# A change to a kernel

A Trainium2 kernel in raw Bass. Each change is traced through the code before it is run; then its result is given, and at the end why.

## The inputs

The reference program's inputs, by name, type and shape:

~~~text
x: float32 [6250, 256]
src: int32 [106250]
dst: int32 [106250]
L0_gnn_Wq1: float32 [64, 256]
L0_gnn_bq1: float32 [64]
L0_gnn_Wk1: float32 [64, 256]
L0_gnn_bk1: float32 [64]
L0_gnn_Wv1: float32 [64, 256]
L0_gnn_bv1: float32 [64]
L0_gnn_Ws1: float32 [64, 256]
L0_gnn_bs1: float32 [64]
L0_gnn_Wq2: float32 [64, 64]
L0_gnn_bq2: float32 [64]
L0_gnn_Wk2: float32 [64, 64]
L0_gnn_bk2: float32 [64]
L0_gnn_Wv2: float32 [64, 64]
L0_gnn_bv2: float32 [64]
L0_gnn_Ws2: float32 [64, 64]
L0_gnn_bs2: float32 [64]
L0_gnn_Wo: float32 [256, 64]
L0_gnn_bo: float32 [256]
L0_ffn_Wr: float32 [256, 8]
L0_ffn_br: float32 [8]
L0_ffn_W1: float32 [8, 256, 256]
L0_ffn_b1: float32 [8, 256]
L0_ffn_g1: float32 [8, 256]
L0_ffn_be1: float32 [8, 256]
L0_ffn_m1: float32 [8, 256]
L0_ffn_v1: float32 [8, 256]
L0_ffn_W2: float32 [8, 256, 256]
L0_ffn_b2: float32 [8, 256]
L0_ffn_g2: float32 [8, 256]
L0_ffn_be2: float32 [8, 256]
L0_ffn_m2: float32 [8, 256]
L0_ffn_v2: float32 [8, 256]
L0_ffn_Wo: float32 [8, 256, 256]
L0_ffn_bo: float32 [8, 256]
~~~

## The kernel

This version passes the check below. Parts that the changes do not touch are left out, as marked.

~~~python
from contextlib import ExitStack
import numpy as np
import concourse.bass as bass
from concourse import mybir
F32 = mybir.dt.float32
F32R = mybir.dt.float32r
BF16 = mybir.dt.bfloat16
I32 = mybir.dt.int32
ALU = mybir.AluOpType
ACT = mybir.ActivationFunctionType
AX = mybir.AxisListType
ts = bass.ts
P = 128
N, E, D = 6250, 106250, 256
HEADS, CH = 4, 16
HC = HEADS * CH
EXPERTS, HID = 8, 256
# ... lines 18 to 22 left out
GROUP = 7
# ... lines 24 to 42 left out
GTOK = GROUP * P
# ... lines 44 to 48 left out
class Steps:
    def __init__(self, eng, done, at=0):
        self.eng, self.done, self.at = eng, done, at
    def __call__(self, instruction):
        self.at = self.at + 1
        instruction.then_inc(self.done, 1)
        self.eng.wait_ge(self.done, self.at)
def build(nc, d):
# ... lines 57 to 65 left out
    with ExitStack() as whole:
        def keep(name, shape, dt=F32):
# ... lines 68 to 109 left out
        with ExitStack() as phase:
            def sb(name, shape, dt=F32):
                return phase.enter_context(nc.sbuf_tensor(name, shape, dt))
            def pb(name):
                return phase.enter_context(nc.psum_tensor(name, [P, 512], F32))
            def sem(name):
                return whole.enter_context(nc.semaphore(name))
# ... lines 117 to 146 left out
            x_in, w_in, edges_in, samples_in, cut_in = (sem(n) for n in (
                "x_in", "w_in", "edges_in", "samples_in", "cut_in"))
            zeroed, filled, constants, numbered, made = (sem(n) for n in (
                "zeroed", "filled", "constants", "numbered", "made"))
            chunk_in = [sem(f"chunk_in{g}") for g in range(NG)]
            chunk_wanted, chunk_ready, started, shifted = (sem(n) for n in (
                "chunk_wanted", "chunk_ready", "started", "shifted"))
            dve_step, stats_done, aggregated, rooted, eps_set = (sem(n) for n in (
                "dve_step", "stats_done", "aggregated", "rooted", "eps_set"))
            rows_ready, masks_made, masks_out = sem("rows_ready"), sem("masks_made"), sem("masks_out")
            xhat_ready, turned, xT_ready, product, projected = (sem(n) for n in (
                "xhat_ready", "turned", "xT_ready", "product", "projected"))
            stored, scattered, cut_got, cut_done = (sem(n) for n in ("stored", "scattered", "cut_got", "cut_done"))
            block = phase.enter_context(nc.Block())
            @block.sync
            def _(sp):
                sp.dma_start(samples_i[:, :], d["samples"].partition_broadcast(P)).then_inc(samples_in, 16)
                sp.dma_start(x_sb[:, :, :], d["x"].rearrange("(i p) c -> p i c", p=P)).then_inc(x_in, 16)
                sp.dma_start(w1t[:, :, :], d["proj1_w"].rearrange("(k p) c -> p k c", p=P)).then_inc(w_in, 16)
                sp.dma_start(b1[:, :], d["proj1_b"].partition_broadcast(P)).then_inc(w_in, 16)
# ... lines 167 to 206 left out
            def _(act):
                act.wait_ge(zeroed, 1)
                fill = qz_t.rearrange("(p r) c -> p (r c)", p=P).rearrange("p (m k n) -> m p k n", m=4, k=8)
                for m in range(4):
                    act.dma_start(fill[m], zeros[:, :].unsqueeze(1).to_broadcast([P, 8, EP * HC // P // 32])).then_inc(filled, 16)
                act.wait_ge(eps_set, 1)
                act.wait_ge(aggregated, 1)
                act.activation(rstd[:, :], mv[:, :, 1], ACT.Sqrt, bias=eps[:, 0:1]).then_inc(rooted, 1)
# ... lines 215 to 249 left out
            def _(dve):
# ... lines 251 to 268 left out
                dve.wait_ge(x_in, 16)
                with dve.Fori(0, NG) as g:
                    for u in range(GROUP):
                        ins = dve.bn_stats(stat[:, ts(GROUP * g + u, 1), :].rearrange("p i c -> p (i c)"), x_sb[:, GROUP * g + u, :])
                    ins.then_inc(stats_done, 1)
                dve.wait_ge(stats_done, NG)
                step_norm = Steps(dve, stats_done, NG)
                layer_norm_moments(step_norm, mv[:, :, 0], mv[:, :, 1], stat)
                dve.sem_inc(aggregated, 1)
                dve.wait_ge(rooted, 1)
# ... lines 279 to 304 left out
                def group(g):
                    for k in range(GROUP + 2):
# ... lines 307 to 311 left out
                        if k >= 2:
                            t = GROUP * g + k - 2
                            dve.wait_ge(product, t + 1)
                            dve.tensor_tensor(proj[:, t, :], psP[(k - 2) % 2][:, 0:PROJ], b1[:, :],
                                              ALU.add).then_inc(projected, 1)
# ... lines 317 to 330 left out
        def edge_phase(layer):
            with ExitStack() as phase:
                def sb(name, shape, dt=F32):
                    return phase.enter_context(nc.sbuf_tensor(f"{name}_{layer}", shape, dt))
# ... lines 335 to 386 left out
                def _(sp):
                    def body(i):
                        for u in range(U):
# ... lines 390 to 395 left out
                            for s in range(STREAMS):
                                sp.dma_start(mask[HC * s:HC * (s + 1), u, :, :].rearrange("p m c -> p (m c)"),
                                             mask_t[s, b - BLOCKS * layer].partition_broadcast(HC)).then_inc(mask_in[u], 16)
# ... lines 399 to 451 left out
                def _(dve):
# ... lines 453 to 463 left out
                    def hold_q(b, u, i):
# ... lines 465 to 468 left out
                        dve.tensor_tensor_scan(held_q[:, h, :], mask[:, u, 0, :], qT[h][:, :],
                                               held_q[:, 1 - h, STEP - 1:STEP], ALU.mult, ALU.add).then_inc(q_held, 1)
# ... lines 471 to 473 left out
                    def maximum(b, u, i):
# ... lines 475 to 481 left out
                        dve.tensor_tensor_scan(now, mask[:, u, 1, :], logit[:, :], last,
                                               ALU.add, ALU.max).then_inc(top_ready, 1)
# ... lines 484 to 489 left out
                        dve.tensor_tensor(gap[:, h, 1, :], gap[:, h, 1, :], mask[:, u, 1, :], ALU.add).then_inc(gaps_ready, 1)
                    def sums(b, u, i):
# ... lines 492 to 497 left out
                        dve.tensor_tensor_scan(run_d[:, u, :], ex[:, h, 1, :], ex[:, h, 0, :],
                                               run_d[:, (u - 1) % U, STEP - 1:STEP], ALU.mult, ALU.add).then_inc(d_summed, 1)
                        dve.wait_ge(weighted, b + 1)
                        wait_past(dve, v_summed, b)
                        dve.tensor_tensor_scan(run_v[:, u, :], ex[:, h, 1, :], wv[:, h, :],
                                               run_v[:, (u - 1) % U, STEP - 1:STEP], ALU.mult, ALU.add).then_inc(v_summed, 1)
# ... lines 504 to 532 left out
        def node_phase():
            with ExitStack() as phase:
                def sb(name, shape, dt=F32):
                    return phase.enter_context(nc.sbuf_tensor(f"{name}_n", shape, dt))
                def pb(name):
                    return phase.enter_context(nc.psum_tensor(f"{name}_n", [P, 512], F32))
                def sem(name):
                    return whole.enter_context(nc.semaphore(f"{name}_n"))
# ... lines 541 to 552 left out
                hT = sb("hT", [HC, 2, P])
# ... lines 554 to 557 left out
                fin_in = [sem(f"fin_in{g}") for g in range(NG)]
                w_in, cut_in, fins, weights_wanted, weights_ready, comb = (sem(n) for n in (
                    "w_in", "cut_in", "fins", "weights_wanted", "weights_ready", "comb"))
                combined, hs_ready, turned, hT_ready, product, projected = (sem(n) for n in (
                    "combined", "hs_ready", "turned", "hT_ready", "product", "projected"))
                stored, scattered, cut_got, cut_done = (sem(n) for n in ("stored", "scattered", "cut_got", "cut_done"))
                skipped = sem("skipped")
                block = phase.enter_context(nc.Block())
                @block.sync
                def _(sp):
                    sp.dma_start(cut[:, :], sum_t[2 * (HALF - 1)].partition_broadcast(P)).then_inc(cut_in, 16)
                    sp.dma_start(w_sb[:, :], d["proj2_w"]).then_inc(w_in, 16)
                    sp.dma_start(b_sb[:, :], d["proj2_b"].partition_broadcast(P)).then_inc(w_in, 16)
# ... lines 571 to 584 left out
                def _(pe):
                    pe.wait_ge(w_in, 16 * 2)
                    def group(g):
                        for k in range(G + 1):
# ... lines 589 to 594 left out
                            if k >= 1:
# ... lines 596 to 599 left out
                                pe.matmul(psP[u % 2][:, 0:D], hT[:, u % 2, :], w_sb[:, :],
# ... lines 601 to 603 left out
                def _(act):
# ... lines 605 to 608 left out
                    def group(g):
                        act.wait_ge(combined, g + 1)
                        for k in range(G):
# ... lines 612 to 616 left out
                                act.activation(hT[:, k % 2, :], psT[k % 2][0:HC, 0:P], ACT.Copy).then_inc(hT_ready, 1)
                    each_group(act, group)
                @block.vector
                def _(dve):
                    dve.wait_ge(cut_in, 16)
                    dve.wait_ge(w_in, 16 * 2)
                    COMB = 14
# ... lines 624 to 627 left out
                    with dve.Fori(0, NG) as g:
                        step = Steps(dve, comb, COMB * g)
                        of = ts(g, G)
                        dve.wait_ge(fins, g + 1)
                        step(dve.tensor_tensor(mb[:, :, :], span_bias[:, of].unsqueeze(2).to_broadcast(all4),
                                               cut[:, MAX:MAX + HEADS].unsqueeze(1).to_broadcast(all4), ALU.add))
# ... lines 634 to 639 left out
                        step(dve.tensor_tensor(part[:, :, :], cut[:, DEN:DEN + HEADS].unsqueeze(1).to_broadcast(all4),
                                               wx[:, :, 1, :], ALU.mult))
                        step(dve.scalar_tensor_tensor(den[:, :, :].rearrange("p i h -> p (i h)"), den[:, :, :].rearrange("p i h -> p (i h)"),
                                                      DEN_EPS, part[:, :, :].rearrange("p i h -> p (i h)"), ALU.add, ALU.add))
                        step(dve.reciprocal(den[:, :, :], den[:, :, :]))
                        step(dve.tensor_tensor(den[:, :, :], den[:, :, :], present[:, of].unsqueeze(2).to_broadcast(all4), ALU.mult))
                        step(dve.tensor_tensor(wx[:, :, :, :], wx[:, :, :, :], den[:, :, :].unsqueeze(2).to_broadcast([P, G, 2, HEADS]), ALU.mult))
                        step(dve.tensor_tensor(by_head(h[:, of, :]), by_head(fin[:, of, 0:HC]),
                                               wx[:, :, 0, :].unsqueeze(3).to_broadcast(all64), ALU.mult))
                        step(dve.tensor_tensor(by_head(ov[:, :, :]), wx[:, :, 1, :].unsqueeze(3).to_broadcast(all64),
                                               cut[:, 0:HC].rearrange("p (h c) -> p h c", c=CH).unsqueeze(1).to_broadcast(all64), ALU.mult))
                        step(dve.tensor_tensor(h[:, of, :], h[:, of, :], ov[:, :, :], ALU.add))
                        step(dve.tensor_tensor(ov[:, :, :], h[:, of, :], proj[:, of, S0:S0 + HC], ALU.add))
                        dve.tensor_scalar(h[:, of, :], ov[:, :, :], 0.0, None, ALU.max).then_inc(combined, 1)
                    with dve.Fori(0, NG) as g:
                        for k in range(G):
                            t = G * g + k
                            dve.wait_ge(product, t + 1)
                            dve.tensor_tensor(proj[:, t, 0:S0], psP[k % 2][:, 0:S0], b_sb[:, 0:S0], ALU.add).then_inc(projected, 1)
                            dve.tensor_tensor(skip[:, t, :], psP[k % 2][:, S0:PROJ], b_sb[:, S0:PROJ], ALU.add).then_inc(skipped, 1)
        def expert_phase():
            with ExitStack() as phase:
                def sb(name, shape, dt=F32):
                    return phase.enter_context(nc.sbuf_tensor(f"{name}_x", shape, dt))
                def pb(name):
                    return phase.enter_context(nc.psum_tensor(f"{name}_x", [P, 512], F32))
                def sem(name):
                    return whole.enter_context(nc.semaphore(f"{name}_x"))
# ... lines 668 to 673 left out
                wt = sb("wt", [P, G, 2, HEADS])
                wx = sb("wx", [P, G, 2, HEADS])
                den = sb("den", [P, G, HEADS])
# ... lines 677 to 685 stand in the diff
                mv = sb("mv", [P, G, 2])
                rstd = sb("rstd", [P, G])
                y_hi = sb("y_hi", [P, KC, GTOK], F32R)
                y_lo = sb("y_lo", [P, KC, GTOK], F32R)
# ... lines 690 to 695 left out
                gT = sb("gT", [EXPERTS, GTOK])
                bo8 = sb("bo8", [EXPERTS, D])
# ... lines 698 to 702 left out
                hid_hi = [sb(f"hid_hi{n}", [P, LH, GTOK], F32R) for n in range(2)]
                hid_lo = [sb(f"hid_lo{n}", [P, LH, GTOK], F32R) for n in range(2)]
                total = sb("total", [P, G, D])
                psH = [pb(f"psH{i}") for i in range(4)]
                psO = [pb(f"psO{i}") for i in range(2)]
                psA = [pb(f"psA{i}") for i in range(2)]
                consts_in, bn_in, bn_eps_set, bn_rooted, bn_step, folded, wr_split = (sem(n) for n in (
# ... lines 710 to 719 stand in the diff
                block = phase.enter_context(nc.Block())
                TURN_H, PROJECT, TURN_Y = 0, 2, 6
                ROUTE, TURN_GATE, BIAS = 10, 11, 13
                USES = 17
                def bank_of(use):
                    return psA[use % 2]
                def reads_before(p, use):
                    return (9 if use % 2 == 0 else 8) * p + use // 2
                def wait_free(pe, p, use):
                    count = reads_before(p, use)
                    if not isinstance(count, int) or count >= 1:
                        pe.wait_ge(bank_read[use % 2], count)
                def wait_read(eng, p, use):
                    eng.wait_ge(bank_read[use % 2], reads_before(p, use) + 1)
                def wait_in_bank(eng, p, use):
                    eng.wait_ge(in_bank, USES * p + use + 1)
                def pairs(use_of_kind):
                    return slice(2 * use_of_kind, min(2 * use_of_kind + 2, G))
                QUADS = (slice(0, 4), slice(4, G))
# ... lines 739 to 741 left out
                OUTS = EXPERTS * G
                FREE_RELUED, FREE_PARTED, FREE_OUT, FREE_ADDED = 2 * 4, 4, G, 2
# ... lines 744 to 750 left out
                    if (e, n) in pieces:
                        pieces[e, n]()
                @block.sync
# ... lines 754 to 760 stand in the diff
                        sp.dma_start(to, name).then_inc(consts_in, 16)
                    with sp.Fori(0, NG) as g:
                        sp.wait_ge(added, FREE_ADDED + OUTS * (g + 1))
# ... lines 764 to 767 left out
                def _(pool):
                    features = d["x"].rearrange("(i p) c -> p i c", p=P)
                    for p in range(NG):
# ... lines 771 to 776 left out
                        if p >= 1:
                            pool.wait_ge(added, FREE_ADDED + OUTS * (p - 1) + G)
                        pool.dma_start(x[:, :, :], features[:, G * p:G * (p + 1), :]).then_inc(x_in, 16)
                    pool.wait_ge(x_in, 16 * NG)
# ... lines 781 to 787 stand in the diff
                            for n, tiles in enumerate(QUADS):
                                wait_free(pe, p, TURN_H + n)
                                for k, u in enumerate(range(tiles.start, tiles.stop)):
                                    ins = pe.matmul(bank_of(TURN_H + n)[0:HC, P * k:P * (k + 1)], h[:, u, :], identity[:, :],
                                                    start=True, stop=True)
                                ins.then_inc(in_bank, 1)
                        def project(uses):
                            def go():
                                wait_read(pe, p, TURN_H)
                                wait_read(pe, p, TURN_H + 1)
                                for n in uses:
                                    wait_free(pe, p, PROJECT + n)
                                    for k, u in enumerate(range(pairs(n).start, pairs(n).stop)):
                                        ins = pe.matmul(bank_of(PROJECT + n)[:, D * k:D * (k + 1)], hT[:, P * u:P * (u + 1)], wo[:, :],
                                                        start=True, stop=True)
                                    ins.then_inc(in_bank, 1)
                            return go
                        def turn_y(uses):
                            def go():
                                pe.wait_ge(y_ready, p + 1)
                                for n in uses:
                                    wait_free(pe, p, TURN_Y + n)
                                    for k, u in enumerate(range(pairs(n).start, pairs(n).stop)):
                                        for c in range(KC):
                                            at = 2 * P * c + P * k
# ... lines 813 to 819 stand in the diff
                        pe.matmul(out, a_hi, b_hi, start=first, stop=False)
                        pe.matmul(out, a_hi, b_lo, start=False, stop=False)
                        return pe.matmul(out, a_lo, b_hi, start=False, stop=last)
                    def experts(g, pieces):
                        def hidden(e, layer):
                            n0 = place[e, layer]
                            for m in range(LH):
                                for half in range(2):
                                    n, of = n0 + 2 * m + half, slice(HTOK * half, HTOK * (half + 1))
# ... lines 829 to 831 left out
                                    for c in range(KC):
                                        hi, lo = (y_hi, y_lo) if layer == 0 else (hid_hi[0], hid_lo[0])
                                        w_at = slice(HID * c + P * m, HID * c + P * (m + 1))
# ... lines 835 to 838 left out
                        def outputs(e):
                            pe.wait_ge(parted, FREE_PARTED + PER * g + place[e, 1] + 4)
                            for u in range(G):
                                n, of = G * e + u, slice(P * u, P * (u + 1))
                                pe.wait_ge(added, OUTS * g + n + 1)
                                for c in range(KC):
                                    w_at = slice(HID * c, HID * (c + 1))
                                    ins = product(psO[n % 2][:, 0:D], c == 0, c == KC - 1,
# ... lines 847 to 849 left out
                        def route():
                            wait_free(pe, g, ROUTE)
                            for u in range(G):
                                of = slice(P * u, P * (u + 1))
                                for c in range(KC):
                                    ins = product(bank_of(ROUTE)[:, EXPERTS * u:EXPERTS * (u + 1)], c == 0, c == KC - 1,
                                                  (y_hi[:, c, of], y_lo[:, c, of]), (wr_hi[:, c, :], wr_lo[:, c, :]))
                            ins.then_inc(in_bank, 1)
                        def turn_gate():
                            pe.wait_ge(gate_ready, g + 1)
                            for n, tiles in enumerate(QUADS):
                                wait_free(pe, g, TURN_GATE + n)
                                for k, u in enumerate(range(tiles.start, tiles.stop)):
                                    ins = pe.transpose(bank_of(TURN_GATE + n)[0:EXPERTS, P * k:P * (k + 1)], gate[:, u, :], identity[:, :])
                                ins.then_inc(in_bank, 1)
                        def biases(uses):
                            wait_read(pe, g, TURN_GATE)
                            wait_read(pe, g, TURN_GATE + 1)
                            for n in uses:
                                wait_free(pe, g, BIAS + n)
                                for k, u in enumerate(range(pairs(n).start, pairs(n).stop)):
                                    ins = pe.matmul(bank_of(BIAS + n)[:, D * k:D * (k + 1)], gT[:, P * u:P * (u + 1)], bo8[:, :],
                                                    start=True, stop=True)
                                ins.then_inc(in_bank, 1)
                        wait_read(pe, g, TURN_Y + 2)
                        wait_read(pe, g, TURN_Y + 3)
                        hidden(0, 0)
                        route()
# ... lines 878 to 893 stand in the diff
                def _(act):
                    act.sem_inc(relued, FREE_RELUED)
                    act.wait_ge(bn_eps_set, 1)
                    act.wait_ge(bn_in, 16)
                    act.activation(scale[:, :, :], bn[:, :, 4, :], ACT.Sqrt, bias=bn_eps[:, 0:1]).then_inc(bn_rooted, 1)
                    def before(p):
                        def merge_weights():
                            act.wait_ge(weights_wanted, p + 1)
                            act.activation(wx[:, :, :, :].rearrange("p i m h -> p (i m h)"),
                                           wt[:, :, :, :].rearrange("p i m h -> p (i m h)"), ACT.Exp).then_inc(weights_ready, 1)
# ... lines 904 to 916 stand in the diff
                        def high_y(uses):
                            def go():
                                for n in uses:
                                    wait_in_bank(act, p, TURN_Y + n)
                                    width = P * (pairs(n).stop - pairs(n).start)
                                    at = P * pairs(n).start
                                    act.activation(y_hi[:, :, at:at + width],
# ... lines 924 to 930 stand in the diff
                            for m in range(LH):
                                for half in range(2):
                                    n, of = place[e, layer] + 2 * m + half, slice(HTOK * half, HTOK * (half + 1))
                                    act.wait_ge(formed, PER * g + n + 1)
                                    act.wait_ge(parted, PER * g + n + 1)
                                    if layer == 1 and m == 0 and half == 0:
                                        act.wait_ge(out_formed, OUTS * g + G * e + G)
                                    at = LH * e + m
                                    for to in (full[:, n % 4, :], hid_hi[layer][:, m, of]):
                                        act.activation(to, psH[n % 4][:, 0:HTOK], ACT.Relu, bias=offset[:, layer, at:at + 1],
                                                       scale=scale[:, layer, at:at + 1]).then_inc(relued, 1)
                        def exponentials():
                            act.wait_ge(gap_ready, g + 1)
                            act.activation(gate[:, :, :].rearrange("p i e -> p (i e)"),
                                           gate[:, :, :].rearrange("p i e -> p (i e)"), ACT.Exp).then_inc(exp_ready, 1)
                        def take_gate():
                            for n, tiles in enumerate(QUADS):
                                wait_in_bank(act, g, TURN_GATE + n)
                                act.activation(gT[:, P * tiles.start:P * tiles.stop],
# ... lines 950 to 964 stand in the diff
                @block.vector
# ... lines 966 to 971 stand in the diff
                    step(dve.reciprocal(scale[:, :, :], scale[:, :, :]))
                    step(dve.tensor_tensor(scale[:, :, :], scale[:, :, :], bn[:, :, 1, :], ALU.mult))
                    step(dve.tensor_tensor(offset[:, :, :], bn[:, :, 0, :], bn[:, :, 3, :], ALU.subtract))
# ... lines 975 to 981 stand in the diff
                    all4 = [P, G, HEADS]
                    all64 = [P, G, HEADS, CH]
                    every = [P, G, EXPERTS]
                    COMB, NORM, SMAX = 14, 8, 5
                    def by_head(a):
                        return a.rearrange("p i (h c) -> p i h c", c=CH)
                    def before(p):
                        of = ts(p, G)
                        def distances():
                            step = Steps(dve, comb, COMB * p)
                            dve.wait_ge(fin_in, 16 * G * (p + 1))
                            step(dve.tensor_tensor(mb[:, :, :], span_bias[:, of].unsqueeze(2).to_broadcast(all4),
                                                   cut[:, MAX:MAX + HEADS].unsqueeze(1).to_broadcast(all4), ALU.add))
                            step(dve.tensor_tensor(mm[:, :, :], mb[:, :, :], fin[:, :, MAX:MAX + HEADS], ALU.max))
                            step(dve.tensor_tensor(wt[:, :, 0, :], fin[:, :, MAX:MAX + HEADS], mm[:, :, :], ALU.subtract))
                            step(dve.tensor_tensor(wt[:, :, 1, :], mb[:, :, :], mm[:, :, :], ALU.subtract))
                            dve.sem_inc(weights_wanted, 1)
                        def sum_parts():
                            step = Steps(dve, comb, COMB * p + 4)
                            dve.wait_ge(weights_ready, p + 1)
                            step(dve.tensor_tensor(den[:, :, :], fin[:, :, DEN:DEN + HEADS], wx[:, :, 0, :], ALU.mult))
                            step(dve.tensor_tensor(part[:, :, :], cut[:, DEN:DEN + HEADS].unsqueeze(1).to_broadcast(all4),
                                                   wx[:, :, 1, :], ALU.mult))
                            step(dve.scalar_tensor_tensor(den[:, :, :].rearrange("p i h -> p (i h)"), den[:, :, :].rearrange("p i h -> p (i h)"),
                                                          DEN_EPS, part[:, :, :].rearrange("p i h -> p (i h)"), ALU.add, ALU.add))
                            step(dve.reciprocal(den[:, :, :], den[:, :, :]))
                            step(dve.tensor_tensor(den[:, :, :], den[:, :, :], present[:, of].unsqueeze(2).to_broadcast(all4), ALU.mult))
                            step(dve.tensor_tensor(wx[:, :, :, :], wx[:, :, :, :], den[:, :, :].unsqueeze(2).to_broadcast([P, G, 2, HEADS]), ALU.mult))
                            step(dve.tensor_tensor(by_head(h[:, :, :]), by_head(fin[:, :, 0:HC]),
                                                   wx[:, :, 0, :].unsqueeze(3).to_broadcast(all64), ALU.mult))
                            step(dve.tensor_tensor(by_head(ov[:, :, :]), wx[:, :, 1, :].unsqueeze(3).to_broadcast(all64),
                                                   cut[:, 0:HC].rearrange("p (h c) -> p h c", c=CH).unsqueeze(1).to_broadcast(all64), ALU.mult))
                        def finish():
                            step = Steps(dve, comb, COMB * p + 12)
# ... lines 1016 to 1036 stand in the diff
                        def moments():
                            dve.wait_ge(stats_done, p + 1)
                            layer_norm_moments(Steps(dve, norm, NORM * p), mv[:, :, 0], mv[:, :, 1], stat)
                            dve.sem_inc(aggregated, 1)
                        def normalise():
                            dve.wait_ge(rooted, p + 1)
                            Steps(dve, norm, NORM * p + 7)(dve.reciprocal(rstd[:, :], rstd[:, :]))
                            for u in range(G):
                                ins = dve.tensor_scalar(y[:, u, :], x[:, u, :], mv[:, u, 0:1], rstd[:, u:u + 1], ALU.subtract, ALU.mult)
                            ins.then_inc(y_ready, 1)
                        def low_y(uses):
                            def go():
                                for n in uses:
                                    dve.wait_ge(y_high, 4 * p + n + 1)
                                    width = P * (pairs(n).stop - pairs(n).start)
                                    at = P * pairs(n).start
                                    dve.tensor_tensor(y_lo[:, :, at:at + width],
# ... lines 1054 to 1062 stand in the diff
                                for half in range(2):
                                    n, of = place[e, layer] + 2 * m + half, slice(HTOK * half, HTOK * (half + 1))
# ... lines 1065 to 1072 stand in the diff
                            dve.sem_inc(bank_read[ROUTE % 2], 1)
# ... lines 1074 to 1079 stand in the diff
                            dve.tensor_tensor(gate[:, :, :], gate[:, :, :], red[:, :].unsqueeze(2).to_broadcast(every), ALU.mult).then_inc(gate_ready, 1)
                        def add_biases(e, uses):
                            dve.wait_ge(added, FREE_ADDED + OUTS * g + G * e)
                            for n in uses:
                                tiles = pairs(n)
                                wait_in_bank(dve, g, BIAS + n)
                                dve.tensor_tensor(total[:, tiles, :], total[:, tiles, :],
                                                  bank_of(BIAS + n)[:, 0:(tiles.stop - tiles.start) * D].rearrange("p (u c) -> p u c", c=D),
                                                  ALU.add).then_inc(bias_added, 1)
                            dve.wait_ge(bias_added, 4 * g + uses[-1] + 1)
                            for n in uses:
                                dve.sem_inc(bank_read[(BIAS + n) % 2], 1)
                        def add_outputs(e):
# ... lines 1093 to 1095 left out
                            for u in range(G):
                                n = G * e + u
                                so_far = x if e == 0 else total
                                dve.wait_ge(out_formed, FREE_OUT + OUTS * g + n + 1)
                                if e >= 1:
                                    dve.wait_ge(added, FREE_ADDED + OUTS * g + n - G + 1)
# ... lines 1102 to 1119 stand in the diff
        node_phase()
        first.close()
        pieces = [P, len(EXPERT_LAYERS) * EXPERTS, KC * HID]
        w_hi = whole.enter_context(nc.sbuf_tensor("expert_w_hi", pieces, F32R))
# ... lines 1124 to 1126 left out
def kernel(**inputs):
    import concourse.bacc as bacc
    from concourse.bass_utils import run_bass_kernel_spmd
    a = {k: np.asarray(v) for k, v in inputs.items()}
    g, f = "L0_gnn_", "L0_ffn_"
    def side_by_side(kind, n):
        q, k, v, skip = (a[f"{g}{kind}{z}{n}"].T for z in "qkvs")
        pairs = np.stack([k, v], axis=-1).reshape(*k.shape[:-1], 2 * HC)
        return np.ascontiguousarray(np.concatenate([q, pairs, skip], axis=-1))
    x = np.zeros((NP, D), np.float32)
    x[:N] = a["x"]
    src = np.zeros(EP, np.int32)
    src[:E] = a["src"]
    dst = np.full(EP, N, np.int32)
    dst[:E] = a["dst"]
    arrays = {
        "x": x,
        "src": np.ascontiguousarray(src.reshape(STREAMS, BLOCKS, TPB, P).transpose(1, 3, 2, 0).reshape(BLOCKS, P, TPB * STREAMS)),
        "dst": dst,
        "prev": np.concatenate([np.full(1, -1, np.int32), dst[:-1]]),
        "samples": np.ascontiguousarray(dst[:E:SCOLS]),
        "edge_rows": dst[:E].reshape(SROWS, SCOLS).copy(),
# ... lines 1149 to 1155 stand in the diff
        "bo8": a[f + "bo"],
        "bn": np.ascontiguousarray(np.stack([[a[f"{f}{k}{n}"] for k in ("b", "g", "be", "m", "v")] for n in (1, 2)])
                                   .reshape(2, 5, EXPERTS * HID // P, P).transpose(3, 0, 1, 2)),
# ... lines 1159 to 1161 left out
    for name, v in arrays.items():
        d[name] = nc.dram_tensor(f"in_{name}", v.shape, mybir.dt.from_np(v.dtype), kind="ExternalInput").ap()
        feed[f"in_{name}"] = v
    d["out"] = nc.dram_tensor("out", (NP, D), F32, kind="ExternalOutput").ap()
# ... lines 1166 to 1168 left out
~~~

## The check

Each version is built for the chip and then run in the instruction-level simulator with its race detector on. The run must end, and the outputs must be finite and agree with the reference within bounds. A version can fail by a data race, a semaphore race, a deadlock, NaN or inf, wrong values, a read of memory that it has not written, or a refusal by the build. The simulator fills memory that was never written with NaN and refuses most reads of bytes that still belong to an earlier tile. The race detector takes semaphore waits and drains, with what follows from them, as order. Queue order serves between TensorE's matmuls and transposes, except in the row-tile case below; on another engine it does not order a compute instruction's write after an earlier compute instruction's read, whatever the distance. It also counts as data races, when nothing orders them, two engines on one PSUM bank and 32-partition quadrant, reads included; two matmuls from different row tiles of one tiling mode into one bank and quadrant; and two Pool instructions in which different Q7 cores both read or both write the same 16 partitions, the cores being counted from each operand's start partition. A wait on an engine's compute instruction covers its earlier compute instructions. Most reads of SBUF or PSUM bytes last written under another tensor's name are refused, padding included.

## Change 1, to the kernel above

~~~diff
--- before.py
+++ after.py
@@ -677,9 +677,8 @@
                 part = sb("part", [P, G, HEADS])
                 ov = sb("ov", [P, G, HC])
                 h = sb("h", [P, G, HC])
-                hT = sb("hT", [HC, GTOK])
-                wo = sb("wo", [HC, D])
-                bo = sb("bo", [P, D])
+                hT = sb("hT", [HC + 1, GTOK])
+                wo = sb("wo", [HC + 1, D])
                 x = sb("x", [P, G, D])
                 y = sb("y", [P, G, D])
                 stat = sb("stat", [P, G, 6])
@@ -710,10 +709,11 @@
                     "consts_in", "bn_in", "bn_eps_set", "bn_rooted", "bn_step", "folded", "wr_split"))
                 fin_in, x_in, combined, weights_wanted, weights_ready, comb = (sem(n) for n in (
                     "fin_in", "x_in", "combined", "weights_wanted", "weights_ready", "comb"))
-                squashed, residual, stats_done, aggregated, rooted, norm, y_ready, y_high = (sem(n) for n in (
-                    "squashed", "residual", "stats_done", "aggregated", "rooted", "norm", "y_ready", "y_high"))
+                residual, stats_done, aggregated, rooted, norm, y_ready, y_high = (sem(n) for n in (
+                    "residual", "stats_done", "aggregated", "rooted", "norm", "y_ready", "y_high"))
                 smax, gap_ready, exp_ready, gate_ready, bias_added = (sem(n) for n in (
                     "smax", "gap_ready", "exp_ready", "gate_ready", "bias_added"))
+                ones = sem("ones")
                 in_bank, bank_read = sem("in_bank"), [sem(f"bank_read{i}") for i in range(2)]
                 formed, relued, parted, out_formed, added, stored = (sem(n) for n in (
                     "hid_formed", "hid_relued", "hid_parted", "out_formed", "out_added", "out_stored"))
@@ -754,7 +754,7 @@
                 def _(sp):
                     sp.sem_inc(stored, 16)
                     sp.dma_start(bn[:, :, :, :], d["bn"]).then_inc(bn_in, 16)
-                    for to, name in ((wo[:, :], d["wo"]), (bo[:, :], d["bo"].partition_broadcast(P)),
+                    for to, name in ((wo[:, :], d["wo_bo"]),
                                      (wr[:, :, :], d["wr"].rearrange("(k p) e -> p k e", p=P)),
                                      (br[:, :], d["br"].partition_broadcast(P)), (bo8[:, :], d["bo8"]),
                                      (cut[:, :], sum_t[2 * (HALF - 1)].partition_broadcast(P))):
@@ -781,7 +781,7 @@
                 @block.tensor
                 def _(pe):
                     pe.sem_inc(out_formed, FREE_OUT)
-                    pe.wait_ge(consts_in, 16 * 6)
+                    pe.wait_ge(consts_in, 16 * 5)
                     def before(p):
                         def turn_h():
                             pe.wait_ge(combined, p + 1)
@@ -813,7 +813,7 @@
                                             ins = pe.transpose(bank_of(TURN_Y + n)[:, at:at + P], y[:, u, P * c:P * (c + 1)], identity[:, :])
                                     ins.then_inc(in_bank, 1)
                             return go
-                        return {(2, 1): turn_h, (3, 0): project((0, 1)), (3, 1): project((2, 3)),
+                        return {(2, 0): turn_h, (2, 1): project((0, 1)), (3, 0): project((2, 3)),
                                 (6, 1): turn_y((0, 1)), (7, 0): turn_y((2, 3))}
                     def product(out, first, last, *operands):
                         (a_hi, a_lo), (b_hi, b_lo) = operands
@@ -878,16 +878,17 @@
                         for e in range(EXPERTS):
                             hidden(e, 1)
                             if e == 1:
-                                turn_gate()
-                            if e == 2:
-                                biases((2, 3))
+                                biases((0, 1))
                             run(pieces, e, 0)
                             if e + 1 < EXPERTS:
                                 hidden(e + 1, 0)
+                            if e == 0:
+                                turn_gate()
                             if e == 1:
-                                biases((0, 1))
+                                biases((2, 3))
                             run(pieces, e, 1)
                             outputs(e)
+                    pe.wait_ge(ones, 1)
                     pe.wait_ge(wr_split, 2)
                     all_groups(pe, before, experts)
                 @block.scalar
@@ -904,13 +905,17 @@
                         def take_h():
                             for n, tiles in enumerate(QUADS):
                                 wait_in_bank(act, p, TURN_H + n)
-                                act.activation(hT[:, P * tiles.start:P * tiles.stop],
+                                act.activation(hT[0:HC, P * tiles.start:P * tiles.stop],
                                                bank_of(TURN_H + n)[0:HC, 0:P * (tiles.stop - tiles.start)],
                                                ACT.Copy).then_inc(bank_read[(TURN_H + n) % 2], 1)
-                        def squash():
-                            wait_read(act, p, PROJECT + 2)
-                            wait_read(act, p, PROJECT + 3)
-                            act.activation(y[:, :, :], y[:, :, :], ACT.Sigmoid).then_inc(squashed, 1)
+                        def squash(uses):
+                            def go():
+                                for n in uses:
+                                    wait_in_bank(act, p, PROJECT + n)
+                                    tiles = pairs(n)
+                                    act.activation(y[:, tiles, :], bank_of(PROJECT + n)[:, 0:D * (tiles.stop - tiles.start)]
+                                                   .rearrange("p (u c) -> p u c", c=D), ACT.Sigmoid).then_inc(bank_read[(PROJECT + n) % 2], 1)
+                            return go
                         def root():
                             act.wait_ge(aggregated, p + 1)
                             act.activation(rstd[:, :], mv[:, :, 1], ACT.Sqrt, bias=eps[:, 0:1]).then_inc(rooted, 1)
@@ -924,7 +929,7 @@
                                                    bank_of(TURN_Y + n)[:, :].rearrange("p (c n) -> p c n", c=KC)[:, :, 0:width],
                                                    ACT.Copy).then_inc(y_high, 1)
                             return go
-                        return {(0, 1): merge_weights, (2, 1): take_h, (4, 0): squash, (5, 1): root,
+                        return {(0, 1): merge_weights, (2, 0): take_h, (2, 1): squash((0, 1)), (3, 1): squash((2, 3)), (5, 1): root,
                                 (6, 1): high_y((0, 1)), (7, 0): high_y((2, 3))}
                     def experts(g, pieces):
                         def hidden(e, layer):
@@ -950,15 +955,14 @@
                                                bank_of(TURN_GATE + n)[0:EXPERTS, 0:P * (tiles.stop - tiles.start)],
                                                ACT.Copy).then_inc(bank_read[(TURN_GATE + n) % 2], 1)
                         hidden(0, 0)
+                        exponentials()
                         for e in range(EXPERTS):
                             hidden(e, 1)
-                            if e == 0:
-                                exponentials()
-                            if e == 1:
-                                take_gate()
                             run(pieces, e, 0)
                             if e + 1 < EXPERTS:
                                 hidden(e + 1, 0)
+                            if e == 0:
+                                take_gate()
                             run(pieces, e, 1)
                     act.wait_ge(folded, 1)
                     all_groups(act, before, experts)
@@ -966,6 +970,7 @@
                 def _(dve):
                     dve.sem_inc(parted, FREE_PARTED)
                     dve.sem_inc(added, FREE_ADDED)
+                    dve.memset(hT[HC:HC + 1, :], 1.0).then_inc(ones, 1)
                     dve.memset(bn_eps[:, :], BN_EPS).then_inc(bn_eps_set, 1)
                     step = Steps(dve, bn_step)
                     dve.wait_ge(bn_rooted, 1)
@@ -975,7 +980,7 @@
                     step(dve.tensor_tensor(offset[:, :, :], offset[:, :, :], scale[:, :, :], ALU.mult))
                     step(dve.tensor_tensor(offset[:, :, :], offset[:, :, :], bn[:, :, 2, :], ALU.add))
                     dve.sem_inc(folded, 1)
-                    dve.wait_ge(consts_in, 16 * 6)
+                    dve.wait_ge(consts_in, 16 * 5)
                     dve.tensor_copy(wr_hi[:, :, :], wr[:, :, :]).then_inc(wr_split, 1)
                     dve.wait_ge(wr_split, 1)
                     dve.tensor_tensor(wr_lo[:, :, :], wr[:, :, :], wr_hi[:, :, :].bitcast(F32), ALU.subtract).then_inc(wr_split, 1)
@@ -1016,21 +1021,17 @@
                             step(dve.tensor_tensor(h[:, :, :], h[:, :, :], ov[:, :, :], ALU.add))
                             step(dve.tensor_tensor(ov[:, :, :], h[:, :, :], skip[:, of, :], ALU.add))
                             dve.tensor_scalar(h[:, :, :], ov[:, :, :], 0.0, None, ALU.max).then_inc(combined, 1)
-                        def project(uses):
+                        def add_x(uses):
                             def go():
+                                if uses[0] == 0:
+                                    dve.wait_ge(x_in, 16 * p + 16)
+                                tiles = slice(pairs(uses[0]).start, pairs(uses[-1]).stop)
                                 for n in uses:
-                                    tiles = pairs(n)
-                                    wait_in_bank(dve, p, PROJECT + n)
-                                    shape = [P, tiles.stop - tiles.start, D]
-                                    dve.tensor_tensor(y[:, tiles, :], bank_of(PROJECT + n)[:, 0:shape[1] * D].rearrange("p (u c) -> p u c", c=D),
-                                                      bo[:, :].unsqueeze(1).to_broadcast(shape), ALU.add).then_inc(bank_read[(PROJECT + n) % 2], 1)
+                                    wait_read(dve, p, PROJECT + n)
+                                dve.tensor_tensor(x[:, tiles, :], x[:, tiles, :], y[:, tiles, :], ALU.add).then_inc(residual, 1)
                             return go
-                        def add_x():
-                            dve.wait_ge(x_in, 16 * p + 16)
-                            dve.wait_ge(squashed, p + 1)
-                            dve.tensor_tensor(x[:, :, :], x[:, :, :], y[:, :, :], ALU.add).then_inc(residual, 1)
                         def statistics():
-                            dve.wait_ge(residual, p + 1)
+                            dve.wait_ge(residual, 2 * p + 2)
                             for u in range(G):
                                 ins = dve.bn_stats(stat[:, u, :], x[:, u, :])
                             ins.then_inc(stats_done, 1)
@@ -1054,9 +1055,9 @@
                                                       bank_of(TURN_Y + n)[:, :].rearrange("p (c n) -> p c n", c=KC)[:, :, 0:width],
                                                       y_hi[:, :, at:at + width].bitcast(F32), ALU.subtract).then_inc(bank_read[(TURN_Y + n) % 2], 1)
                             return go
-                        return {(0, 1): distances, (1, 0): sum_parts, (1, 1): finish,
-                                (3, 0): project((0, 1)), (3, 1): project((2, 3)), (4, 1): add_x, (5, 0): statistics,
-                                (5, 1): moments, (6, 0): normalise, (6, 1): low_y((0, 1)), (7, 0): low_y((2, 3))}
+                        return {(0, 1): lambda: (distances(), sum_parts()), (1, 0): finish,
+                                (3, 0): add_x((0, 1)), (4, 0): add_x((2, 3)), (4, 1): statistics, (5, 0): moments,
+                                (6, 0): normalise, (6, 1): low_y((0, 1)), (7, 0): low_y((2, 3))}
                     def experts(g, pieces):
                         def low_parts(e, layer):
                             for m in range(LH):
@@ -1065,8 +1066,9 @@
                                     dve.wait_ge(relued, FREE_RELUED + 2 * (PER * g + n + 1))
                                     dve.tensor_tensor(hid_lo[layer][:, m, of], full[:, n % 4, :], hid_hi[layer][:, m, of].bitcast(F32),
                                                       ALU.subtract).then_inc(parted, 1)
-                        def softmax():
+                        def score():
                             step = Steps(dve, smax, SMAX * g)
+                            dve.wait_ge(added, FREE_ADDED + OUTS * g)
                             wait_in_bank(dve, g, ROUTE)
                             step(dve.tensor_tensor(gate[:, :, :], bank_of(ROUTE)[:, 0:G * EXPERTS].rearrange("p (u e) -> p u e", e=EXPERTS),
                                                    br[:, :].unsqueeze(1).to_broadcast(every), ALU.add))
@@ -1074,6 +1076,8 @@
                             step(dve.tensor_reduce(red[:, :], gate[:, :, :], AX.X, ALU.max))
                             step(dve.tensor_tensor(gate[:, :, :], gate[:, :, :], red[:, :].unsqueeze(2).to_broadcast(every), ALU.subtract))
                             dve.sem_inc(gap_ready, 1)
+                        def weigh():
+                            step = Steps(dve, smax, SMAX * g + 3)
                             dve.wait_ge(exp_ready, g + 1)
                             step(dve.tensor_reduce(red[:, :], gate[:, :, :], AX.X, ALU.add))
                             step(dve.reciprocal(red[:, :], red[:, :]))
@@ -1102,18 +1106,19 @@
                                 dve.scalar_tensor_tensor(total[:, u, :], psO[n % 2][:, 0:D], gate[:, u, e:e + 1], so_far[:, u, :],
                                                          ALU.mult, ALU.add).then_inc(added, 1)
                         low_parts(0, 0)
+                        score()
                         for e in range(EXPERTS):
                             low_parts(e, 1)
                             if e == 0:
-                                softmax()
-                            if e == 2:
-                                add_biases(2, (2, 3))
+                                weigh()
+                            if e == 1:
+                                add_biases(1, (0, 1))
                             run(pieces, e, 0)
                             if e + 1 < EXPERTS:
                                 low_parts(e + 1, 0)
                             add_outputs(e)
                             if e == 1:
-                                add_biases(2, (0, 1))
+                                add_biases(2, (2, 3))
                             run(pieces, e, 1)
                     all_groups(dve, before, experts)
         edge_phase(0)
@@ -1149,7 +1154,7 @@
         "cut": dst[HALF:HALF + 16].reshape(16, 1).copy(),
         "proj1_w": side_by_side("W", 1), "proj1_b": side_by_side("b", 1),
         "proj2_w": side_by_side("W", 2), "proj2_b": side_by_side("b", 2),
-        "wo": np.ascontiguousarray(a[g + "Wo"].T), "bo": a[g + "bo"],
+        "wo_bo": np.concatenate([a[g + "Wo"].T, a[g + "bo"][None]]),
         "wr": a[f + "Wr"], "br": a[f + "br"],
         "expert_w": np.ascontiguousarray(np.stack([a[f + n] for n in EXPERT_LAYERS]).reshape(-1, KC, P, HID)
                                          .transpose(0, 2, 1, 3).reshape(-1, P, KC * HID)),
~~~

### Trace

1. Hunks in order.
   - `hT` and `wo` grow from 64 to 65 partitions; `bo` goes.
   - Semaphore `squashed` goes and `ones` comes.
   - The constant loads become five.
   - The PE wait becomes `16 * 5`.
   - PE pieces: `turn_h` moves to (2,0), `project` to (2,1) and (3,0).
   - PE `turn_gate` and `biases` move earlier, and a wait on `ones` is added.
   - ACT: `take_h` writes `hT[0:HC]`, and `squash(uses)` reads PSUM banks directly and raises `bank_read`.
   - ACT: `exponentials` and `take_gate` move earlier.
   - DVE: a memset of `hT[64:65]`, and the constants wait.
   - DVE: `project` becomes `add_x(uses)`, with `residual` counted twice per group and new keys.
   - DVE: `softmax` is split into `score` and `weigh`, and `add_biases` moves.
   - Host: `wo_bo` has 65 rows.

2. Constants. The loop now issues `wo_bo`, `wr`, `br`, `bo8` and `cut`: 5 DMAs, 80 increments. Both printed waits ask 80, the full total, so no partial count can satisfy them. `wo_bo` joins `Wo.T` [64,256] and `bo[None]` [1,256] into [65,256], the shape of `wo[:, :]`. `np.concatenate` may keep a Fortran layout, but the shape and logical values are right. How line 1161 onward hands it over is not printed; the printed `feed` keeps the array itself.

3. Row 64 of `hT`. `dve.memset(hT[HC:HC + 1, :], 1.0).then_inc(ones, 1)` starts at partition 64, a quadrant start, on one partition. ACT writes rows 0 to 63 only. PE reads all 65 after `pe.wait_ge(ones, 1)`, which stands before `all_groups`. The row is never rewritten, so one increment serves every group. The product is [65,128] against [65,256], fp32, giving 256 columns per tile and two tiles per bank (512 fp32). Both matmuls use `start=True` and `stop=True` on disjoint columns. The Trainium skill says `first_mm` clears bits and not data, so the first tile survives.

4. Bank numbering. Uses 0 to 16 must be issued by PE in numeric order, since `wait_in_bank` counts `17p + use + 1`. For group g with pieces of p = g+1, the new PE order is:
   - hidden(0,0), route (10), hidden(0,1), hidden(1,0), turn_gate (11, 12), outputs(0);
   - hidden(1,1), biases 13 and 14, hidden(2,0), biases 15 and 16, outputs(1);
   - hidden(2,1), turn_h (0, 1 of p), hidden(3,0), project 2 and 3, outputs(2);
   - hidden(3,1), project 4 and 5;
   - turn_y 6 to 9 at (6,1) and (7,0).
   The order is strictly ascending.

5. Reads per bank. Even uses number 9 and odd ones 8. The readers that raise `bank_read`: 0 and 1 ACT, 2 to 5 ACT (formerly DVE), 6 to 9 DVE, 10 DVE, 11 and 12 ACT, 13 to 16 DVE. Each still raises `bank_read` once. For p=0, use 4 waits `bank_read[0] >= 2`: one from `take_h`, one from squash n=0. For p=1, use 0 waits 9, which use 16's reader in group 0 supplies. Could two increments of one bank compete for a wait? Each read waits `in_bank` for its use (`low_y` through ACT's `y_high`), and each PE use waits for the previous reader through `wait_free`, so increments are a chain. The same chain keeps PE and reader off one bank together.

6. Softmax split. `score` makes three steps (add, max, subtract) at `SMAX * g`, and `weigh` starts at `SMAX * g + 3` with two: total 5 = SMAX. May `score` overwrite `gate` while group g-1 is still using it? DVE readers end with `dve.wait_ge(added, FREE_ADDED + OUTS * g)`. PE's transposes of g-1 precede route of g, and `wait_in_bank(dve, g, ROUTE)` covers them because the skill says matmuls complete in program order. ACT's exponential of g-1 was waited for through `exp_ready`.

7. Start of a group, looking for a cycle. PE runs hidden(0,0) and route without needing `score`. ACT does hidden(0,0), then waits `gap_ready`. DVE does low_parts(0,0), then `score`, needing route only. ACT then raises `exp_ready` and takes hidden(0,1). DVE does low_parts(0,1), then `weigh`. PE has passed hidden(1,0), which needs hidden(0,1) evacuated, and then waits `gate_ready`: raised by `weigh`, which waits on nothing after that point of PE. ACT does hidden(1,0), then `take_gate`. No cycle.

8. Pieces at (0,1). DVE reaches them after add_outputs(0), which needs PE outputs(0), issued after turn_gate. `distances` raises `weights_wanted`; `sum_parts` waits `weights_ready`, given by ACT's (0,1) after `take_gate`. ACT is not waiting on later DVE work. `comb` counts 4 + 8 + 2 = 14, unchanged. `h` is now written earlier, in e=0 of g; PE's last reads were turn_h of p-1, long before route of g, which DVE has waited for in `score`. `finish` at (1,0) raises `combined` before turn_h at (2,0) asks for it.

9. Biases. PE's 13 and 14 wait for `take_gate` reads (`wait_read` on 11 and 12), which also order `gT`. DVE `add_biases(1, (0,1))` waits `added >= 2 + OUTS*g + 7`, so expert 0 has written all of `total`. It waits `bias_added 4g+2` before add_outputs(1) reads it. PE's 15 waits for 13's reader, which DVE reaches after low_parts(1,1); PE issued hidden(1,1) and hidden(2,0) first. After add_outputs(1), `add_biases(2, (2,3))` waits for 14 additions, then `4g+4`. PE's outputs(1) follows biases 15 and 16 and does not need their reader. turn_h on PE waits for 15 and 16 to be read, which DVE does at the end of e=1. This closes.

10. `squash`. y tiles 0 to 3 are written from banks 0 and 1, tiles 4, 5 and 6 later; `pairs(3)` is slice(6,7), width 256. Is an old y still being read? Turn_y of p-1 is PE work before project of p, and `wait_in_bank` on project covers it. DVE's older reads of y end before `y_ready`, which turn_y waited for. ACT reads PSUM and writes SBUF in fp32, both legal. The missing bias is row 64 of the product.

11. `add_x`. For p=0 it waits `bank_read[0] >= 2` and `bank_read[1] >= 2`, then uses 4 and 5 with 3 and 3: ACT completions that mean y is written, because the increment hangs on the sigmoid itself. `x_in` is waited on the first call and stays passed on the second. Two `residual` increments per group match `2 * p + 2`: 2, 4, and so on, so statistics see both halves. The first call replaces x at e=3, after expert 0 has used the old x; the x load already waits for that.

12. Later pieces. ACT squash((0,1)) at (2,1) precedes DVE (3,0); squash((2,3)) at (3,1) precedes DVE (4,0). PE project((2,3)) at (3,0) waits for the (2,1) sigmoid, which needs only earlier PE work. `moments` at (5,0) feeds `root` at ACT (5,1), then `normalise` at (6,0). `normalise` overwrites y after `residual` was waited, so add_x's reads are finished. In the prologue the same keys run consecutively and the same arrows point backwards only.

13. SBUF: 65 partitions cost no more bytes per partition, and dropping `bo` frees 1 KiB. Removed waits on `squashed` are replaced by `wait_read`; no printed user of `squashed` or `bo` remains.

14. Weighing. The riskiest new access is ACT's sigmoid from the shared banks into `y`, closed by `wait_in_bank(act, p, PROJECT + n)` and the `bank_read` it raises. The reordering keeps use numbers ascending and shows no cycle. What remains is the layout of `wo_bo` and the omitted lines of `all_groups`. The forecast is a pass.

Verdict before the run: it passes the check (chance of passing: 88 in 100).

### Result

The version passed the check.

## Why change 1 passed

A near version failed with a data race:

~~~text
RaceCondition: Single-core race (core 0)
WRITE(gate_x) without proper synchronization with prior op READ(gate_x) which is DVE instruction #2756, but this WRITE is only synchronized with DVE instructions through #2755.
[cut]
~~~

From that version to this one:

~~~diff
--- before.py
+++ after.py
@@ -1069,4 +1069,5 @@
                         def score():
                             step = Steps(dve, smax, SMAX * g)
+                            dve.wait_ge(added, FREE_ADDED + OUTS * g)
                             wait_in_bank(dve, g, ROUTE)
                             step(dve.tensor_tensor(gate[:, :, :], bank_of(ROUTE)[:, 0:G * EXPERTS].rearrange("p (u e) -> p u e", e=EXPERTS),
~~~

The tightest spot is `gate`. The change moves its first write, the add in `score`, from after `low_parts(0, 1)` to straight after `low_parts(0, 0)`, close behind the previous group's `add_outputs(7)`, whose instructions read `gate[:, u, e:e + 1]`.

The check's stated rule decides: queue order on VectorE does not put a write after an earlier read. `wait_in_bank(dve, g, ROUTE)` does not cover the last readers: before its last output PE waits only for `added` of 56·(g−1)+56. Two of those counts are `FREE_ADDED`, so that group's last two adds stay uncovered. The near version's message fits: #2756 is likely one of them, and the write likely `score`'s first step.

`dve.wait_ge(added, FREE_ADDED + OUTS * g)` asks for all 56·g earlier adds. In group 0 it asks for 2, already given.

In the old place a longer chain served. With four tiles per hidden layer, ACT's first tile of `hidden(0, 1)` waits on `parted`, with 4 free, for the new group's first subtraction. DVE issues that after the last add, and a wait covers earlier instructions. `low_parts(0, 1)` then waits for `relued`. (`place` is not printed; the 4 follows from issue order.)

Whether silicon would corrupt `gate` without the wait was not run.

On a chip. No chip run of this version is shown, and a pass in the simulator leaves that open.

The trace in hindsight. The forecast was right. Step 6 decided it: it asked whether `score` may overwrite `gate` and closed it with the `added` wait, the one line the near version lacks. It did not work out why the route wait alone falls short. Step 14 ranked the sigmoid into `y` as riskiest, while the near version shows `gate` to be a tight spot. Steps 2 and 14 left the host layout of `wo_bo` open, and step 14 also `all_groups`; step 12's prologue claim rests on that unprinted function. The pass settles these for the simulator.

To carry over. When a VectorE write moves earlier in a software-pipelined loop, recount which waits cover the previous trip's last VectorE reads of that buffer, subtracting the free counts preloaded into each semaphore.
